# Split of the source-index load, move of the row-offset scaling to the scalar engine, and piecewise centring and scaling of the wide late gather units

A Trainium2 kernel in raw Bass, reviewed for correctness before it was run.

## The reference

~~~python
import numpy as np
import jax
import jax.numpy as jnp
def _softmax(x, axis=-1):
    return jax.nn.softmax(x, axis=axis)
def _gelu(x):
    return jax.nn.gelu(x, approximate=True)
def _silu(x):
    return jax.nn.silu(x)
def _sigmoid(x):
    return jax.nn.sigmoid(x)
def _layernorm(x, axis=-1, eps=1e-05):
    m = jnp.mean(x, axis=axis, keepdims=True)
    v = jnp.var(x, axis=axis, keepdims=True)
    return (x - m) / jnp.sqrt(v + eps)
def _scatter_add(tgt, idx, src, axis=0):
    return tgt.at[idx].add(src)
def _segment_sum(src, seg, n):
    return jax.ops.segment_sum(src, seg, n)
kernel_name = 'mk_gnn_preln_d1_gnn_r64_02fad3'
def setup_inputs(seed: int=0):
    np.random.seed(seed)
    _w = jnp.asarray
    def _rec_inputs():
        import jax
        import jax.numpy as jnp
        _gk = jax.random.key(seed)
        x = -0.000929 + 1 * jax.random.normal(jax.random.fold_in(_gk, 1), (100000, 32), jnp.float32)
        src = jax.random.randint(jax.random.fold_in(_gk, 2), (25000,), 0, 100000, jnp.int32)
        dst = jax.random.randint(jax.random.fold_in(_gk, 3), (25000,), 0, 100000, jnp.int32)
        _o = jnp.argsort(dst, stable=True)
        src = src[_o]
        dst = dst[_o]
        edge_attr_4 = 0.00086875 + 0.999764 * jax.random.normal(jax.random.fold_in(_gk, 11), (25000, 4), jnp.float32)
        edge_attr_8 = jax.random.uniform(jax.random.fold_in(_gk, 12), (25000, 8), jnp.float32, 0.0, 1)
        return (x, src, dst, edge_attr_4, edge_attr_8)
    x, src, dst, edge_attr_4, edge_attr_8 = _rec_inputs()
    def _L0_gnn_setup():
        import jax, jax.numpy as jnp
        import numpy as np
        N = 512
        E = 8192
        MUL = 8
        NB = 8
        HR = 64
        NTP = 4 * MUL * MUL
        AVG_NEI = 16.0
        INV_SQRT3 = 1.0 / np.sqrt(3.0)
        ALPHA = 1.0 / np.sqrt(2.0 * MUL)
        key = jax.random.key(seed)
        ks = jax.random.split(key, 12)
        h = jax.random.normal(ks[0], (N, 4 * MUL), jnp.float32)
        edge_index = jax.random.randint(ks[1], (2, E), 0, N)
        edge_sh = jax.random.normal(ks[2], (E, 4), jnp.float32)
        edge_radial = jax.random.uniform(ks[3], (E, NB), jnp.float32)
        def lin(k, fi, fo):
            return (jax.random.normal(k, (fi, fo), jnp.float32) / np.sqrt(fi)).astype(jnp.float32)
        W1 = lin(ks[4], NB, HR)
        b1 = jnp.zeros((HR,), jnp.float32)
        W2 = lin(ks[5], HR, HR)
        b2 = jnp.zeros((HR,), jnp.float32)
        W3 = lin(ks[6], HR, NTP)
        b3 = jnp.zeros((NTP,), jnp.float32)
        Ws = jax.random.normal(ks[7], (MUL, MUL), jnp.float32)
        Wv = jax.random.normal(ks[8], (MUL, MUL), jnp.float32)
        return dict(h=h, edge_index=edge_index, edge_sh=edge_sh, edge_radial=edge_radial, n_atoms=N, W1=W1, b1=b1, W2=W2, b2=b2, W3=W3, b3=b3, Ws=Ws, Wv=Wv)
    _L0_gnn_all = _L0_gnn_setup()
    _L0_gnn_in = {k: v for k, v in _L0_gnn_all.items() if k in ('W1', 'b1', 'W2', 'b2', 'W3', 'b3', 'Ws', 'Wv')}
    del _L0_gnn_all
    return {'x': x, 'src': src, 'dst': dst, 'edge_attr_4': edge_attr_4, 'edge_attr_8': edge_attr_8, 'L0_gnn_W1': _L0_gnn_in['W1'], 'L0_gnn_b1': _L0_gnn_in['b1'], 'L0_gnn_W2': _L0_gnn_in['W2'], 'L0_gnn_b2': _L0_gnn_in['b2'], 'L0_gnn_W3': _L0_gnn_in['W3'], 'L0_gnn_b3': _L0_gnn_in['b3'], 'L0_gnn_Ws': _L0_gnn_in['Ws'], 'L0_gnn_Wv': _L0_gnn_in['Wv']}
def reference(x, src, dst, edge_attr_4, edge_attr_8, L0_gnn_W1, L0_gnn_b1, L0_gnn_W2, L0_gnn_b2, L0_gnn_W3, L0_gnn_b3, L0_gnn_Ws, L0_gnn_Wv):
    import jax
    import jax.numpy as jnp
    def _L0_gnn_ref(h, edge_index, edge_sh, edge_radial, n_atoms, W1, b1, W2, b2, W3, b3, Ws, Wv):
        import jax, jax.numpy as jnp
        import numpy as np
        N = 512
        E = 8192
        MUL = 8
        NB = 8
        HR = 64
        NTP = 4 * MUL * MUL
        AVG_NEI = 16.0
        INV_SQRT3 = 1.0 / np.sqrt(3.0)
        ALPHA = 1.0 / np.sqrt(2.0 * MUL)
        src, dst = (edge_index[0], edge_index[1])
        x = jax.nn.silu(edge_radial @ W1 + b1)
        x = jax.nn.silu(x @ W2 + b2)
        tpw = x @ W3 + b3
        P = MUL * MUL
        W00 = tpw[:, 0 * P:1 * P].reshape(-1, MUL, MUL)
        W110 = tpw[:, 1 * P:2 * P].reshape(-1, MUL, MUL)
        W01 = tpw[:, 2 * P:3 * P].reshape(-1, MUL, MUL)
        W10 = tpw[:, 3 * P:4 * P].reshape(-1, MUL, MUL)
        hs = h[:, :MUL]
        hv = h[:, MUL:].reshape(-1, MUL, 3)
        hs_e = hs[src]
        hv_e = hv[src]
        sh0 = edge_sh[:, 0]
        sh1 = edge_sh[:, 1:4]
        m0 = ALPHA * (jnp.einsum('eu,euw->ew', hs_e * sh0[:, None], W00) + INV_SQRT3 * jnp.einsum('eui,ei,euw->ew', hv_e, sh1, W110))
        m1 = ALPHA * (jnp.einsum('eu,ei,euw->ewi', hs_e, sh1, W01) + jnp.einsum('eui,euw->ewi', hv_e * sh0[:, None, None], W10))
        messages = jnp.concatenate([m0, m1.reshape(-1, 3 * MUL)], axis=-1)
        agg = jax.ops.segment_sum(messages, dst, num_segments=n_atoms) / np.sqrt(AVG_NEI)
        self0 = hs @ Ws / np.sqrt(MUL)
        self1 = jnp.einsum('nui,uw->nwi', hv, Wv) / np.sqrt(MUL)
        h_self = jnp.concatenate([self0, self1.reshape(-1, 3 * MUL)], axis=-1)
        return h_self + agg
    edge_index = jnp.stack([src, dst])
    h = jnp.maximum(_layernorm(x, axis=-1), 0.0)
    x = x + _L0_gnn_ref(h, edge_index, edge_attr_4, edge_attr_8, 100000, L0_gnn_W1, L0_gnn_b1, L0_gnn_W2, L0_gnn_b2, L0_gnn_W3, L0_gnn_b3, L0_gnn_Ws, L0_gnn_Wv)
    return x
_drawn_inputs = setup_inputs
def setup_inputs(seed=0):
    import zlib
    import numpy as np
    out = dict(_drawn_inputs(seed))
    spreads = {'L0_gnn_b1': (0.0, 0.8), 'L0_gnn_b2': (0.0, 2.0), 'L0_gnn_b3': (0.0, 2.0)}
    factors = {'edge_attr_4': 3.787,
     'edge_attr_8': 8.0,
     'L0_gnn_W1': 4.731,
     'L0_gnn_W2': 4.337,
     'L0_gnn_W3': 3.972,
     'L0_gnn_Ws': 8.0,
     'L0_gnn_Wv': 6.018}
    for name, (base, spread) in spreads.items():
        noise = np.random.default_rng([zlib.crc32(name.encode()), seed]).standard_normal(out[name].shape)
        drawn = base * np.exp(spread * noise) if base else spread * noise
        out[name] = jnp.asarray(drawn.astype(out[name].dtype))
    for name, factor in factors.items():
        out[name] = (out[name] * factor).astype(out[name].dtype)
    return out
~~~

## The kernel before

This version passed the check below.

Parts that the change does not touch are left out, as marked.

~~~python
import itertools
import numpy as np
import concourse.bass as bass
from concourse import mybir
from contextlib import ExitStack
def gnn_layer(nc, x, src, dst, edge_sh, edge_radial, W1, b1, W2, b2, W3, b3, Ws, Wv, out):
    f32, bf16, i32, u8 = mybir.dt.float32, mybir.dt.bfloat16, mybir.dt.int32, mybir.dt.uint8
    ALU = mybir.AluOpType
    ACT = mybir.ActivationFunctionType
    X = mybir.AxisListType.X
    ds = bass.ds
    P = 128
    N, D = x.shape
    E = src.shape[0]
    MUL = Ws.shape[0]
    NB, HR = W1.shape
    NTP = W3.shape[1]
    EPS = 1e-5
    SCALE = float(1.0 / np.sqrt(2.0 * MUL) / np.sqrt(16.0))
    INV_SQRT3 = float(1.0 / np.sqrt(3.0))
    SELF = float(1.0 / np.sqrt(MUL))
    R = 16
    FULL = N // (P * R)
    CH = [(c * P * R, P, R) for c in range(FULL)]
    rest = N - FULL * P * R
    R2 = rest // P // 4 * 4
    CH.append((FULL * P * R, P, R2))
    P3 = (rest - R2 * P) // 4
    CH.append((FULL * P * R + R2 * P, P3, 4))
    NCH = len(CH)
    XS = 8
    DBODY = 8
    DLOOP = FULL // DBODY
    T = E // P
    TAIL = E - T * P
    UT, BT = 8, 4
    NU = T // UT
    NQ = 2 * NU + 1
    assert T + 1 == NU * UT + BT and TAIL > 0
    EARLY = NU // 2
    assert EARLY * 4 == FULL
    GT, RT, RA = 10, 14, 3
    G1 = T + 1 - RT
    G2 = G1 + RA
    EW = UT * NB
    GF = EARLY * GT
    PASSES = NU // 2
    LATE_UNITS = [range(GF, GF + 30), range(GF + 30, G1), range(G1, NU * UT), range(NU * UT, T + 1)]
    LATE = len(LATE_UNITS)
    GW = max(len(tiles) for tiles in LATE_UNITS)
    CENTRED = {0: EARLY, 1: EARLY + 1, PASSES - 3: EARLY + 2}
    SCALED = {0: EARLY - 1, 1: EARLY, 2: EARLY + 1, PASSES - 2: EARLY + 2}
    DR = D + 1
    BW = BT * P
    NS = 4
    er_main = edge_radial[0:T * P, :].rearrange("(p t) k -> p (t k)", p=P)
    sh_main = edge_sh[0:T * P, :].rearrange("(p t) k -> p (t k)", p=P)
    dst_main = dst[0:T * P].rearrange("(p t) -> p t", p=P)
    src_main = src[0:T * P].rearrange("(p t) -> p t", p=P)
    src_tail = src[T * P:E].rearrange("(n a) -> n a", a=1)
    ctx = ExitStack()
    with ctx:
        def sb(name, shape, dt=f32):
            return ctx.enter_context(nc.sbuf_tensor(name, shape, dt))
        def sem(name):
            return ctx.enter_context(nc.semaphore(name))
# ... lines 67 to 137 left out
        ps = ctx.enter_context(nc.psum_tensor("ps", [P, 8 * 512], f32))
        def bank(b, n=1):
            return ps[:, b * 512:(b + n) * 512]
        psXT = [bank(0), bank(1)]
        psXC = [bank(2), bank(3)]
        psY = [bank(4), bank(5)]
        psV = [bank(6)[:, 0:R], bank(6)[:, R:2 * R]]
        psTP = [bank(0, 2), bank(2, 2)]
        psMLP = bank(7)
        psER = bank(6)[:, 0:P]
        nsum = bank(7)[:, 0:2 * R].rearrange("p (k r) -> p k r", k=2)
        gsum_ps = bank(7)[:, 2 * R:2 * R + GT]
        grstd_ps = bank(7)[:, 2 * R + GT:2 * R + 2 * GT]
        psDT = bank(4)
        psSUM = bank(5)[:, 0:BT * DR]
        names = """selfw_zero zeroed w_loaded selfw_loaded selfw_scaled selfw_placed pool_const dve_const b3_split b3_placed
            spare_stored landed dst_pad dst_loaded dst_cast sh_loaded
            xsum_done xc_done xT_ready xT_copied xc_ready rs_done v_ready y_ready std_done rstd_done y_scaled o_done
            gsum_done gc_done gsq_done gvar_done gstd_done grstd_done h_done
            erT_ready erT_copied l1_ready x1_done l2_ready x2_done
            dot_done coef_done tp_ready prod_done red_done outer_done msg_done
            dcol_done dT_ready sq_done eq_done first_done idxf_done idx_done
            sum_ready sums_done scattered scattered_next scattered_last idxc_done carry_done er_loaded rows_at dve_zero b3_scaled""".split()
        s = {n: sem(n) for n in names}
        x_loaded = [sem(f"x_loaded{i}") for i in range(XS)]
        stored = [sem(f"stored{i}") for i in range(XS)]
        src_loaded, row_loaded = sem("src_loaded"), sem("row_loaded")
        gathered = [sem(f"gathered{i}") for i in range(EARLY)]
        gathered_late = [sem(f"gathered_late{i}") for i in range(2)]
        gathered_row = [sem(f"gathered_row{i}") for i in range(RT)]
        def rows(ap, c, base):
            _, p, r = CH[min(base, NCH - 1)]
            r0 = c * (P * R) if base < FULL else CH[base][0]
            return ap[ds(r0, p * r), :].rearrange("(p r) d -> p (r d)", p=p), p, r * D
        x_bytes = x.bitcast(u8).rearrange("n d -> (n d)").rearrange("(a n) -> a n", a=1)
        block = ctx.enter_context(nc.Block(no_gpsimd_drain=True))
        @block.sync
        def _(sp):
            def load_x(c, base):
                if base >= XS:
                    sp.wait_ge(s["o_done"], c - XS + 1)
                v, p, n = rows(x, c, base)
                sp.dma_start(xin[0:p, base % XS, 0:n], v).then_inc(x_loaded[base % XS], 16)
            sp.dma_start(src_all[:, 0:T], src_main).then_inc(src_loaded, 16)
            for c in range(2):
                load_x(c, c)
            sp.wait_ge(s["selfw_zero"], 1)
            sp.dma_start(wself32[0:MUL, 0:MUL], Ws).then_inc(s["selfw_loaded"], 16)
            for i in range(3):
                with nc.allow_non_contiguous_dma(reason="64 weights"):
                    sp.dma_start(wself32[MUL + i:D:3, MUL + i:D:3], Wv).then_inc(s["selfw_loaded"], 16)
            for c in range(2, 4):
                load_x(c, c)
            sp.dma_start(row_i[:, 0:(RT - 1) * P].rearrange("a (p t) -> a p t", p=P),
                         src[0:T * P].rearrange("(a p t) -> a p t", a=1, p=P)[:, :, G1:T]).then_inc(row_loaded, 16)
            sp.dma_start(row_i[:, (RT - 1) * P:(RT - 1) * P + TAIL], src[T * P:E].rearrange("(a n) -> a n", a=1))\
              .then_inc(row_loaded, 16)
            sp.wait_ge(s["selfw_scaled"], 1)
            for g in range(4):
                sp.dma_start(wself[g * D:(g + 1) * D, g * D:(g + 1) * D], wself32[:, :]).then_inc(s["selfw_placed"], 16)
            sp.wait_ge(s["zeroed"], 1)
            for k in range(4):
                sp.wait_ge(s["xT_ready"], k + 1)
                load_x(k + 4, k + 4)
                if k == 0:
                    for h in range(2):
                        sp.dma_start(b3raw[:, h * NTP:(h + 1) * NTP], b3.rearrange("(a n) -> a n", a=1)).then_inc(s["w_loaded"], 16)
                        sp.dma_start(w3raw[h * HR:(h + 1) * HR, h * NTP:(h + 1) * NTP], W3).then_inc(s["w_loaded"], 16)
                if k == 1:
                    for h in range(2):
                        sp.dma_start(w2blk[h * HR:(h + 1) * HR, h * HR:(h + 1) * HR], W2).then_inc(s["w_loaded"], 16)
                        sp.dma_start(b1col[h * HR:(h + 1) * HR, :], b1.rearrange("(n a) -> n a", a=1)).then_inc(s["w_loaded"], 16)
                        sp.dma_start(b2col[h * HR:(h + 1) * HR, :], b2.rearrange("(n a) -> n a", a=1)).then_inc(s["w_loaded"], 16)
                if k == 2:
                    sp.dma_start(dst_i[:, 0:T], dst_main).then_inc(s["dst_loaded"], 16)
                    sp.dma_start(sh_all[:, 0:T * 4], sh_main).then_inc(s["sh_loaded"], 16)
                for t in (2 * k, 2 * k + 1):
                    pair, half = t // BT * 2 + t % 2, t % BT // 2
                    sp.dma_start(w1big[t * NB:(t + 1) * NB, pair, half * HR:(half + 1) * HR], W1)\
                      .then_inc(s["w_loaded"], 16)
            sp.dma_start(er_all[:, 0:T * NB], er_main).then_inc(s["er_loaded"], 16)
            sp.dma_start(er_all[0:TAIL, T * NB:(T + 1) * NB], edge_radial[T * P:E, :]).then_inc(s["er_loaded"], 16)
            sp.dma_start(sh_all[0:TAIL, T * 4:T * 4 + 4], edge_sh[T * P:E, :]).then_inc(s["sh_loaded"], 16)
            sp.wait_ge(s["dst_pad"], 1)
            sp.dma_start(dst_i[0:TAIL, T:T + 1], dst[T * P:E].rearrange("(n a) -> n a", a=1)).then_inc(s["dst_loaded"], 16)
            sp.dma_start(out[N:N + BT * P, :].rearrange("(p r) d -> p (r d)", p=P), spare0[:, :]).then_inc(s["spare_stored"], 16)
            late_rows = iter([(t, p) for t in range(G2, T + 1) for p in range(P if t < T else TAIL)])
            OF_ROWS = (RT - 1) * P + TAIL
            offsets = []
            def gather_rows(count):
                for t, p in itertools.islice(late_rows, count):
                    o = (t - G1) * P + p
                    if o % 32 == 0:
                        _, offsets[:] = nc.values_load_multi_w_load_instructions(
                            row_at[0:1, o:min(o + 32, OF_ROWS)], engines=[mybir.EngineType.SP], min_val=0, max_val=(N - 1) * D * 4,
                            skip_runtime_bounds_check_because="src holds rows of x")
                    sp.dma_start(xg[p:p + 1, t * D:(t + 1) * D].bitcast(u8), x_bytes[:, ds(offsets[o % 32], D * 4)])\
                      .then_inc(gathered_row[t - G1], 16)
            sp.wait_ge(s["rows_at"], 1)
            gather_rows(16)
            for c in range(XS, NCH):
                load_x(c, c)
                if c < FULL:
                    gather_rows(7)
            gather_rows(P * RT)
        @block.gpsimd
        def _(pool):
            pool.memset(ident[:, :], 0.0).then_inc(s["pool_const"], 1)
            pool.wait_ge(s["pool_const"], 1)
            pool.affine_select(out=ident[:, :], in_=ident[:, :], compare_op=ALU.not_equal, fill=1.0, base=0,
                               pattern=[[-1, P]], channel_multiplier=1).then_inc(s["pool_const"], 1)
            pool.iota(rank_w[:, :], pattern=[[1, 1]], base=(127 + 63) << 23, channel_multiplier=-(1 << 23))\
                .then_inc(s["pool_const"], 1)
            pool.iota(trash_i[:, :], pattern=[[P, BT]], base=N, channel_multiplier=1).then_inc(s["pool_const"], 1)
            pool.iota(dst_i[:, T:T + 1], pattern=[[1, 1]], base=N + (BT - 1) * P, channel_multiplier=1)\
                .then_inc(s["dst_pad"], 1)
            def gather(t):
                signal = gathered[t // GT] if t < GF else gathered_late[int(t >= GF + 30)]
                pool.indirect_dma_start(xg[:, t * D:(t + 1) * D], None, x,
                                        bass.IndirectOffsetOnAxis(ap=src_all[:, t:t + 1], axis=0)).then_inc(signal, 16)
            pool.wait_ge(src_loaded, 16)
            for t in range(G1):
                gather(t)
            def scatter(q, k):
                def tile(a, signal):
                    pool.indirect_dma_start(out, bass.IndirectOffsetOnAxis(ap=idx_i[:, k % NS, a:a + 1], axis=0),
                                            sums[:, k % NS, a * DR:a * DR + D], None, compute_op=ALU.add)\
                        .then_inc(signal, 16)
                pool.wait_ge(s["idx_done"], q + 1)
                if k != 0:
                    pool.wait_ge(s["scattered"], q * 32)
                tile(3, s["scattered"])
                if k != 0:
                    pool.wait_ge(s["scattered_next"], q * 16)
                tile(2, s["scattered"])
                if k != 0:
                    pool.wait_ge(s["scattered_last"], q * 16)
                pool.nop(nofuse=True).then_inc(s["landed"], 1)
                tile(1, s["scattered_next"])
                tile(0, s["scattered_last"])
            for k in range(XS):
                pool.wait_ge(stored[k], 16 * len(range(k, NCH, XS)))
            pool.wait_ge(s["spare_stored"], 16)
            for q in range(NQ):
                scatter(q, q)
            pool.wait_ge(s["scattered"], NQ * 32)
            pool.wait_ge(s["scattered_next"], NQ * 16)
            pool.wait_ge(s["scattered_last"], NQ * 16)
        @block.scalar
        def _(act):
            def copy_xT(c, base):
                _, p, r = CH[base]
                n = r // 4 * P if base >= FULL else R * D
                act.wait_ge(s["xT_ready"], c + 1)
                if base >= 4:
                    act.wait_ge(s["xc_ready"], c - 3)
                act.activation(xTs[:, base // 2 % 2, 0:n], psXT[0][:, 0:n], ACT.Copy).then_inc(s["xT_copied"], 2)
            def relu_square(c, base):
                _, p, r = CH[base]
                n = r // 4 * P if base >= FULL else R * D
                if base % 2 == 0:
                    act.wait_ge(s["xc_ready"], c + 1)
# ... lines 300 to 316 left out
            def feat_square(n, w):
                act.wait_ge(s["gc_done"], n + 1)
                act.activation(gsq[:, 0:w * D], gc[:, 0:w * D], ACT.Square).then_inc(s["gsq_done"], 1)
            def feat_std(n, w):
                act.wait_ge(s["gvar_done"], n + 1)
# ... lines 322 to 325 left out
            def mlp_in(u, k):
                act.wait_ge(s["erT_ready"], u + 1)
                if k > 0:
                    act.wait_ge(s["l1_ready"], u)
                act.activation(erT[:, :], psER[0:EW, :] if k > 0 else psMLP[0:EW, 0:P], ACT.Copy).then_inc(s["erT_copied"], 1)
            def mlp_one(u, k, w=4 * P):
                act.wait_ge(s["l1_ready"], u + 1)
# ... lines 333 to 340 left out
            def dst_col(q, k):
                if k >= NS:
                    act.wait_ge(s["sq_done"], q - NS + 2)
                act.activation(dcol[:, k % NS, :], dst_f[:, ds(q * BT, BT)], ACT.Copy).then_inc(s["dcol_done"], 1)
            rows_of_tiles = iter([(t, p) for t in range(G1, G2) for p in range(P)])
            offsets = []
            def gather_rows(count):
                for t, p in itertools.islice(rows_of_tiles, count):
                    if p % 32 == 0:
                        o = (t - G1) * P + p
                        _, offsets[:] = nc.values_load_multi_w_load_instructions(
                            row_at[0:1, o:o + 32], engines=[mybir.EngineType.Activation], min_val=0, max_val=(N - 1) * D * 4,
                            skip_runtime_bounds_check_because="src holds rows of x")
                    act.dma_start(xg[p:p + 1, t * D:(t + 1) * D].bitcast(u8), x_bytes[:, ds(offsets[p % 32], D * 4)])\
                       .then_inc(gathered_row[t - G1], 16)
            def store(c, base):
                act.wait_ge(s["o_done"], c + 1)
                v, p, n = rows(out, c, base)
                act.dma_start(v, oc[0:p, base % XS, 0:n]).then_inc(stored[base % XS], 16)
            def node_step(c, base, i):
                if base < NCH and base % 2 == 0:
                    copy_xT(c, base)
                if 1 <= base <= NCH:
                    relu_square(c - 1, base - 1)
                if 2 <= base <= NCH + 1:
                    node_std(c - 2, base - 2)
                if base >= 4:
                    store(c - 4, base - 4)
                n = 2 * i + base % 8 // 4 - 1
                if base % 4 == 1 and base >= 9:
                    feat_std(n - 1, GT)
                if base % 4 == 3 and base >= 7:
                    feat_square(n, GT)
                if base == FULL:
                    act.wait_ge(s["dst_cast"], 1)
                    for q in range(3):
                        dst_col(q, q)
            for k in range(DBODY):
                node_step(k, k, 0)
                if k == 7:
                    act.wait_ge(s["b3_split"], 1)
                    act.dma_start(b3rows[1:2, :], b3mid[:, :]).then_inc(s["b3_placed"], 16)
                    act.dma_start(b3rows[2:3, :], b3lo[:, :]).then_inc(s["b3_placed"], 16)
            with act.Fori(1, DLOOP) as i:
                for k in range(DBODY):
                    node_step(i * DBODY + k, k + DBODY, i)
            for c in range(FULL, NCH + 2):
                node_step(c, c, DLOOP)
            def copy_sums(q, k):
                act.wait_ge(s["sum_ready"], q + 1)
                if k >= NS:
                    act.wait_ge(s["landed"], q - NS + 2)
                act.activation(sums[:, k % NS, :], psSUM, ACT.Copy).then_inc(s["sums_done"], 1)
            def dst_square(q, k):
                act.wait_ge(s["dT_ready"], q + 1)
                act.wait_ge(s["dcol_done"], q + 1)
                if k >= 1:
                    act.wait_ge(s["eq_done"], q)
                if k >= 1:
                    act.activation(csq[:, 0:2 * P], psDT[:, 2 * P:BW], ACT.Square, bias=dcol[:, (k - 1) % NS, 0:1], scale=-1.0)
                    act.activation(csq[:, 2 * P:3 * P], psDT[:, 3 * P:BW], ACT.Square, bias=dcol[:, (k - 1) % NS, 1:2],
                                   scale=-1.0)
                for b in range(BT):
                    m = act.activation(dsq[:, b * BW:b * BW + (BT - b) * P], psDT[:, b * P:BW], ACT.Square,
                                       bias=dcol[:, k % NS, b:b + 1], scale=-1.0)
                m.then_inc(s["sq_done"], 1)
            def dst_equal(q, k):
# ... lines 408 to 413 left out
                act.activation(e.rearrange("p (b n) -> p b n", b=BT)[:, :, 0:P],
                               dsq[:, :].rearrange("p (b n) -> p b n", b=BT)[:, :, 0:P], ACT.Relu,
                               bias=onecol[:, :], scale=-4.0)
                if k >= 1:
                    for a, o in ((0, slice(0, 2 * P)), (1, slice(2 * P, 3 * P))):
                        act.activation(ceq[:, k % 2, o], csq[:, o], ACT.Relu, bias=onecol[:, :], scale=-4.0,
                                       accum_out=ccnt[:, (k - 1) % NS, a:a + 1])
                if k >= 1:
# ... lines 422 to 428 left out
            for c in range(NCH - 2, NCH):
                store(c, c)
            act.wait_ge(s["rows_at"], 1)
            mlp_in(0, 0)
            mlp_one(0, 0)
# ... lines 434 to 439 left out
            def width(n):
                return GT if n < EARLY else len(LATE_UNITS[n - EARLY])
            def edge_pass(v, first, last, roots=None, squares=None):
                for h in range(2):
                    u, k = 2 * v + h, (h if first else h + 4)
# ... lines 445 to 481 left out
        def _(pe):
# ... lines 483 to 526 left out
            def er_turn(u, k):
# ... lines 528 to 530 left out
                if k == 0:
                    pe.wait_ge(s["er_loaded"], 32)
                    pe.wait_ge(s["xc_done"], NCH - 1)
                    pe.wait_ge(s["h_done"], EARLY - 1)
                    pe.transpose(psMLP[0:EW, 0:P], rows_in, ident[:, :]).then_inc(s["erT_ready"], 1)
                    return
# ... lines 537 to 645 left out
        def _(dve):
# ... lines 647 to 669 left out
            dve.wait_ge(s["pool_const"], 2)
            dve.tensor_tensor(center[:, :], center[:, :], ident[:, :], ALU.add).then_inc(s["dve_const"], 1)
            def scale_weights():
                dve.wait_ge(s["w_loaded"], 16 * (2 + 8 + UT))
# ... lines 674 to 696 left out
            def row_sums(c, base):
                _, p, r = CH[base]
                dve.wait_ge(x_loaded[base % XS], loaded_count(c, base))
                dve.tensor_reduce(nsum[0:p, base // 2 % 2, 0:r], xin[0:p, base % XS, 0:r * D].rearrange("p (r d) -> p r d", d=D),
                                  X, ALU.add).then_inc(s["xsum_done"], 2)
            def centre_rows(c, base):
                _, p, r = CH[base]
# ... lines 704 to 707 left out
                dve.scalar_tensor_tensor(out=xc[0:p, k, 0:r * D].rearrange("p (r d) -> p r d", d=D),
                                         in0=nsum[0:p, k, 0:r].rearrange("p (r a) -> p r a", a=1).to_broadcast([p, r, D]),
                                         scalar=-1.0 / D, in1=xin[0:p, base % XS, 0:r * D].rearrange("p (r d) -> p r d", d=D),
                                         op0=ALU.mult, op1=ALU.add).then_inc(s["xc_done"], 2)
            def loaded_count(c, base):
                return 16 * (c // XS + 1)
            def node_rstd(c, base):
                _, p, r = CH[base]
                dve.wait_ge(s["std_done"], c + 1)
                dve.reciprocal(nrstd[0:p, base % 2, 0:r], nstd[0:p, base % 2, 0:r]).then_inc(s["rstd_done"], 1)
            def node_scale(c, base):
                _, p, r = CH[base]
                dve.wait_ge(s["y_ready"], c + 1)
                dve.wait_ge(s["rstd_done"], c + 1)
                y = psY[base % 2][0:p, 0:r * D].rearrange("p (r d) -> p r d", d=D)
                dve.tensor_tensor(y, y, nrstd[0:p, base % 2, 0:r].rearrange("p (r a) -> p r a", a=1).to_broadcast([p, r, D]),
                                  ALU.mult).then_inc(s["y_scaled"], 1)
            def node_add(c, base):
                _, p, r = CH[base]
                dve.wait_ge(s["y_scaled"], c + 1)
                if base >= XS:
                    dve.wait_ge(stored[base % XS], store_count(c, base))
                dve.tensor_tensor(oc[0:p, base % XS, 0:r * D], psY[base % 2][0:p, 0:r * D], xin[0:p, base % XS, 0:r * D],
                                  ALU.add).then_inc(s["o_done"], 1)
            def store_count(c, base):
                return 16 * (c // XS)
            def gathered_rows(t0, w):
                return xg[:, ds(t0 * D, w * D)].rearrange("p (t d) -> p t d", d=D)
            def feat_sum(n, t0, w, sums_of=gsum):
                dve.tensor_reduce(sums_of[:, 0:w], gathered_rows(t0, w), X, ALU.add).then_inc(s["gsum_done"], 1)
            def feat_centre(n, t0, w, sums_of=gsum):
                dve.wait_ge(s["gsum_done"], n + 1)
                if n > 0:
                    dve.wait_ge(s["h_done"], n)
                dve.scalar_tensor_tensor(out=gc[:, 0:w * D].rearrange("p (t d) -> p t d", d=D),
                                         in0=sums_of[:, 0:w].rearrange("p (t a) -> p t a", a=1).to_broadcast([P, w, D]),
                                         scalar=-1.0 / D, in1=gathered_rows(t0, w), op0=ALU.mult, op1=ALU.add)\
                   .then_inc(s["gc_done"], 1)
            def feat_var(n, w):
                dve.wait_ge(s["gsq_done"], n + 1)
                dve.tensor_reduce(gvar[:, 0:w], gsq[:, 0:w * D].rearrange("p (t d) -> p t d", d=D), X, ALU.add)\
                   .then_inc(s["gvar_done"], 1)
            def feat_rstd(n, w, rstd=grstd):
                dve.wait_ge(s["gstd_done"], n + 1)
                dve.reciprocal(rstd[:, 0:w], gstd[:, 0:w]).then_inc(s["grstd_done"], 1)
            def feat_scale(n, t0, w, rstd=grstd):
                dve.wait_ge(s["grstd_done"], n + 1)
                dve.scalar_tensor_tensor(out=h_all[:, ds(t0 * D, w * D)].rearrange("p (t d) -> p t d", d=D),
                                         in0=gc[:, 0:w * D].rearrange("p (t d) -> p t d", d=D), scalar=0.0,
                                         in1=rstd[:, 0:w].rearrange("p (t a) -> p t a", a=1).to_broadcast([P, w, D]),
                                         op0=ALU.max, op1=ALU.mult).then_inc(s["h_done"], 1)
            def node_step(c):
                base, n = c, (c - 6) // 4 if c % 4 == 2 else (c - 4) // 4
                ahead = base % 2 == 1 and base + 2 < NCH
                out_too = 2 <= base <= NCH + 1
                centring = base % 4 == 2 and base >= 6
                scaling = centring and base >= 10
                if ahead:
                    row_sums(c + 2, base + 2)
                sums_of = gsum_ps if n < EARLY - 1 else gsum
                if scaling:
                    feat_rstd(n - 1, GT, grstd_ps)
                if centring:
                    dve.wait_ge(gathered[n], 16 * GT)
                    feat_sum(n, n * GT, GT, sums_of)
                if out_too:
                    node_rstd(c - 2, base - 2)
                if scaling:
                    feat_scale(n - 1, (n - 1) * GT, GT, grstd_ps)
                if base % 4 == 0 and base >= 8:
                    feat_var(n - 1, GT)
                if ahead:
                    centre_rows(c + 2, base + 2)
                if out_too:
                    node_scale(c - 2, base - 2)
                if centring:
                    feat_centre(n, n * GT, GT, sums_of)
                if out_too:
                    node_add(c - 2, base - 2)
            row_sums(1, 1)
            centre_rows(1, 1)
            dve.wait_ge(s["selfw_loaded"], 64)
            dve.tensor_scalar(wself32[:, :], wself32[:, :], SELF, None, ALU.mult).then_inc(s["selfw_scaled"], 1)
            for k in range(DBODY):
                node_step(k)
                if k == 3:
                    dve.wait_ge(row_loaded, 32)
                    dve.tensor_scalar(row_at[:, 0:(RT - 1) * P].rearrange("a (t p) -> a p t", p=P),
                                      row_i[:, 0:(RT - 1) * P].rearrange("a (p t) -> a p t", p=P), float(D * 4), None, ALU.mult)
                    dve.tensor_scalar(row_at[:, (RT - 1) * P:(RT - 1) * P + TAIL], row_i[:, (RT - 1) * P:(RT - 1) * P + TAIL],
                                      float(D * 4), None, ALU.mult).then_inc(s["rows_at"], 1)
                if k == 6:
                    scale_weights()
            dve.wait_ge(s["pool_const"], 4)
            dve.tensor_copy(trash[:, :], trash_i[:, :])
            rw = rank_w[:, :].bitcast(f32)
            dve.tensor_scalar(rank_max[:, :], rw, 2.5, None, ALU.mult)
            for k in range(2):
                for b in range(BT):
                    dve.tensor_copy(msg[:, k, b, D:DR], rw)
            dve.wait_ge(s["dst_loaded"], 32)
            dve.tensor_copy(dst_f[:, :], dst_i[:, :]).then_inc(s["dst_cast"], 1)
            dve.wait_ge(s["dst_cast"], 1)
            dve.tensor_tensor(dmt_all[:, :].rearrange("p (q t) -> p q t", t=BT),
                              dst_f[:, :].rearrange("p (q t) -> p q t", t=BT),
                              trash[:, :].rearrange("p (a t) -> p a t", a=1).to_broadcast([P, NQ, BT]), ALU.subtract)
            for c in range(DBODY, NCH + 2):
                node_step(c)
            def coefs(u, k, w=UT):
                t0 = u * UT
                hs = h_all[:, ds(t0 * D, w * D)].rearrange("p (t d) -> p t d", d=D)[:, :, 0:MUL]
                hv = h_all[:, ds(t0 * D, w * D)].rearrange("p (t d) -> p t d", d=D)[:, :, MUL:D]
                sh = sh_all[:, ds(t0 * 4, w * 4)].rearrange("p (t k) -> p t k", k=4)
                c = coef[:, k % 2, 0:w, :]
                dp = dotp[:, 0:w * 24].rearrange("p (t u i) -> p t u i", u=MUL, i=3)
                dve.tensor_tensor(dp, hv.rearrange("p t (u i) -> p t u i", i=3),
                                  sh[:, :, 1:4].rearrange("p t (a i) -> p t a i", a=1).to_broadcast([P, w, MUL, 3]),
                                  ALU.mult)
                m = dve.tensor_tensor(c[:, :, 0:MUL], hs, sh[:, :, 0:1].to_broadcast([P, w, MUL]), ALU.mult)
                m.then_inc(s["dot_done"], 1)
                dve.tensor_tensor(c[:, :, 3 * MUL:6 * MUL].rearrange("p t (i u) -> p t i u", i=3),
                                  hv.rearrange("p t (u i) -> p t i u", i=3),
                                  sh[:, :, 0:1].rearrange("p t (a i) -> p t a i", a=1).to_broadcast([P, w, 3, MUL]),
                                  ALU.mult)
                dve.tensor_copy(c[:, :, 2 * MUL:3 * MUL], hs)
                dve.wait_ge(s["dot_done"], u + 1)
                dve.tensor_reduce(c[:, :, MUL:2 * MUL], dp, X, ALU.add).then_inc(s["coef_done"], 1)
            def index_rank(q, k):
                dve.wait_ge(s["sums_done"], q + 1)
                rank = sums[:, k % NS, :].rearrange("p (t d) -> p t d", d=DR)[:, :, D]
                dve.scalar_tensor_tensor(out=first[:, :], in0=rank, scalar=rank_max[:, :], in1=dmt_all[:, ds(q * BT, BT)],
                                         op0=ALU.is_lt, op1=ALU.mult).then_inc(s["first_done"], 1)
            def index_later(q, k):
                dve.wait_ge(s["eq_done"], q + 1)
                dve.wait_ge(s["first_done"], q + 1)
                dve.scalar_tensor_tensor(out=idx_f[:, :], in0=lcnt[:, k % NS, :], scalar=0.5, in1=first[:, :],
                                         op0=ALU.is_lt, op1=ALU.mult).then_inc(s["idxf_done"], 1)
            def index_carry(q, k):
                dve.wait_ge(s["idxf_done"], q + 1)
                dve.scalar_tensor_tensor(out=carry[:, k % 2, :, :],
                                         in0=idx_f[:, 0:2].rearrange("p (t a) -> p t a", a=1).to_broadcast([P, 2, D]), scalar=-0.5,
                                         in1=sums[:, k % NS, 0:2 * DR].rearrange("p (t d) -> p t d", d=DR)[:, :, 0:D],
                                         op0=ALU.is_lt, op1=ALU.mult).then_inc(s["carry_done"], 1)
                dve.wait_ge(s["eq_done"], q + 2)
                dve.wait_ge(s["carry_done"], q + 1)
                dve.scalar_tensor_tensor(out=idx_f[:, 0:2], in0=ccnt[:, k % NS, :], scalar=0.5, in1=idx_f[:, 0:2],
                                         op0=ALU.is_lt, op1=ALU.mult).then_inc(s["idxc_done"], 1)
            def index_out(q, k, last=False):
                if last:
                    dve.wait_ge(s["idxf_done"], q + 1)
                else:
                    dve.wait_ge(s["idxc_done"], q + 1)
                dve.tensor_tensor(idx_i[:, k % NS, :], idx_f[:, :], trash[:, :], ALU.add).then_inc(s["idx_done"], 1)
            def products(q, k, u):
                r = k % 2
# ... lines 863 to 877 left out
            def sum_vectors(q, k):
                dve.wait_ge(s["prod_done"], q + 1)
                dve.tensor_reduce(red[:, :, :, :], prod[:, :, 128:384].rearrange("p t (g w u) -> p t g w u", u=MUL, w=MUL),
                                  X, ALU.add).then_inc(s["red_done"], 1)
            def sum_scalars(q, k):
                if k >= 2:
# ... lines 884 to 893 left out
            def vectors(q, k):
                dve.wait_ge(s["outer_done"], q + 1)
                dve.tensor_tensor(msg[:, k % 2, :, MUL:D].rearrange("p t (w i) -> p t w i", i=3),
                                  outer[:, :, :].rearrange("p t (w i) -> p t w i", i=3),
                                  red[:, :, 1:4, :].rearrange("p t i w -> p t w i"), ALU.add).then_inc(s["msg_done"], 1)
            dve.wait_ge(s["sh_loaded"], 32)
            def late_landed(n):
# ... lines 901 to 903 left out
                else:
                    for t in tiles:
                        dve.wait_ge(gathered_row[t - G1], 16 * (P if t < T else TAIL))
            def unit(n):
                return (n * GT, GT) if n < EARLY else (LATE_UNITS[n - EARLY][0], len(LATE_UNITS[n - EARLY]))
            def edge_pass(v, first):
                scaled, centred = SCALED.get(v), CENTRED.get(v)
                for h in range(2):
                    u, ku = 2 * v + h, (h if first else h + 4)
                    dve.wait_ge(s["h_done"], EARLY - 1 + len([w for w in SCALED if w < v + h]))
                    coefs(u, ku)
                    if first and h == 1:
# ... lines 916 to 961 left out
            feat_scale(n, *unit(n))
            dve.wait_ge(s["h_done"], EARLY + LATE)
            coefs(NU, NU, BT)
            products(q, q, NU)
# ... lines 966 to 972 left out
_INS = ["x", "src", "dst", "edge_attr_4", "edge_attr_8", "L0_gnn_W1", "L0_gnn_b1", "L0_gnn_W2", "L0_gnn_b2",
        "L0_gnn_W3", "L0_gnn_b3", "L0_gnn_Ws", "L0_gnn_Wv"]
def kernel(**inputs):
# ... lines 976 to 981 left out
    for name in _INS:
        a = _np.ascontiguousarray(inputs[name])
        arrays[f"in_{name}_dram"] = a
        args.append(nc.dram_tensor(f"in_{name}_dram", a.shape, _mybir.dt.from_np(a.dtype), kind="ExternalInput").ap())
    n, d = inputs["x"].shape
    spare = 4 * 128
    args.append(nc.dram_tensor("out_dram", (n + spare, d), _mybir.dt.float32, kind="ExternalOutput").ap())
# ... lines 989 to 992 left out
~~~

## The change

The first gathers should start sooner, so the first four columns of `src_all` arrive in their own small DMA with its own semaphore, and only the later gathers wait for the rest. The multiplication that turns row numbers into byte offsets moves from the vector engine to the scalar engine, one node step earlier, which takes work off the busier engine. The centring and scaling of gather units wider than ten tiles is cut into pieces of five tiles. A long two-input vector instruction then no longer holds the SBUF port shared with GpSimd for its whole length.

~~~diff
--- before.py
+++ after.py
@@ -41,8 +41,9 @@
     assert EARLY * 4 == FULL
     GT, RT, RA = 10, 14, 3
     G1 = T + 1 - RT
     G2 = G1 + RA
+    FIRST = 4
     EW = UT * NB
     GF = EARLY * GT
     PASSES = NU // 2
     LATE_UNITS = [range(GF, GF + 30), range(GF + 30, G1), range(G1, NU * UT), range(NU * UT, T + 1)]
@@ -160,9 +161,9 @@
             sum_ready sums_done scattered scattered_next scattered_last idxc_done carry_done er_loaded rows_at dve_zero b3_scaled""".split()
         s = {n: sem(n) for n in names}
         x_loaded = [sem(f"x_loaded{i}") for i in range(XS)]
         stored = [sem(f"stored{i}") for i in range(XS)]
-        src_loaded, row_loaded = sem("src_loaded"), sem("row_loaded")
+        src_first, src_loaded, row_loaded = sem("src_first"), sem("src_loaded"), sem("row_loaded")
         gathered = [sem(f"gathered{i}") for i in range(EARLY)]
         gathered_late = [sem(f"gathered_late{i}") for i in range(2)]
         gathered_row = [sem(f"gathered_row{i}") for i in range(RT)]
         def rows(ap, c, base):
@@ -177,9 +178,10 @@
                 if base >= XS:
                     sp.wait_ge(s["o_done"], c - XS + 1)
                 v, p, n = rows(x, c, base)
                 sp.dma_start(xin[0:p, base % XS, 0:n], v).then_inc(x_loaded[base % XS], 16)
-            sp.dma_start(src_all[:, 0:T], src_main).then_inc(src_loaded, 16)
+            sp.dma_start(src_all[:, 0:FIRST], src_main[:, 0:FIRST]).then_inc(src_first, 16)
+            sp.dma_start(src_all[:, FIRST:T], src_main[:, FIRST:]).then_inc(src_loaded, 16)
             for c in range(2):
                 load_x(c, c)
             sp.wait_ge(s["selfw_zero"], 1)
             sp.dma_start(wself32[0:MUL, 0:MUL], Ws).then_inc(s["selfw_loaded"], 16)
@@ -254,10 +256,12 @@
             def gather(t):
                 signal = gathered[t // GT] if t < GF else gathered_late[int(t >= GF + 30)]
                 pool.indirect_dma_start(xg[:, t * D:(t + 1) * D], None, x,
                                         bass.IndirectOffsetOnAxis(ap=src_all[:, t:t + 1], axis=0)).then_inc(signal, 16)
-            pool.wait_ge(src_loaded, 16)
+            pool.wait_ge(src_first, 16)
             for t in range(G1):
+                if t == FIRST:
+                    pool.wait_ge(src_loaded, 16)
                 gather(t)
             def scatter(q, k):
                 def tile(a, signal):
                     pool.indirect_dma_start(out, bass.IndirectOffsetOnAxis(ap=idx_i[:, k % NS, a:a + 1], axis=0),
@@ -376,8 +380,15 @@
                     for q in range(3):
                         dst_col(q, q)
             for k in range(DBODY):
                 node_step(k, k, 0)
+                if k == 2:
+                    whole = (RT - 1) * P
+                    act.wait_ge(row_loaded, 32)
+                    act.activation(row_at[:, 0:whole].rearrange("a (t p) -> a p t", p=P),
+                                   row_i[:, 0:whole].rearrange("a (p t) -> a p t", p=P), ACT.Copy, scale=float(D * 4))
+                    act.activation(row_at[:, whole:whole + TAIL], row_i[:, whole:whole + TAIL], ACT.Copy, scale=float(D * 4))\
+                       .then_inc(s["rows_at"], 1)
                 if k == 7:
                     act.wait_ge(s["b3_split"], 1)
                     act.dma_start(b3rows[1:2, :], b3mid[:, :]).then_inc(s["b3_placed"], 16)
                     act.dma_start(b3rows[2:3, :], b3lo[:, :]).then_inc(s["b3_placed"], 16)
@@ -732,18 +743,21 @@
             def store_count(c, base):
                 return 16 * (c // XS)
             def gathered_rows(t0, w):
                 return xg[:, ds(t0 * D, w * D)].rearrange("p (t d) -> p t d", d=D)
+            def parts(w):
+                return [(0, w)] if w <= GT else [(a, min(5, w - a)) for a in range(0, w, 5)]
             def feat_sum(n, t0, w, sums_of=gsum):
                 dve.tensor_reduce(sums_of[:, 0:w], gathered_rows(t0, w), X, ALU.add).then_inc(s["gsum_done"], 1)
             def feat_centre(n, t0, w, sums_of=gsum):
                 dve.wait_ge(s["gsum_done"], n + 1)
                 if n > 0:
                     dve.wait_ge(s["h_done"], n)
-                dve.scalar_tensor_tensor(out=gc[:, 0:w * D].rearrange("p (t d) -> p t d", d=D),
-                                         in0=sums_of[:, 0:w].rearrange("p (t a) -> p t a", a=1).to_broadcast([P, w, D]),
-                                         scalar=-1.0 / D, in1=gathered_rows(t0, w), op0=ALU.mult, op1=ALU.add)\
-                   .then_inc(s["gc_done"], 1)
+                for a, n in parts(w):
+                    m = dve.scalar_tensor_tensor(out=gc[:, a * D:(a + n) * D].rearrange("p (t d) -> p t d", d=D),
+                                                 in0=sums_of[:, a:a + n].rearrange("p (t b) -> p t b", b=1).to_broadcast([P, n, D]),
+                                                 scalar=-1.0 / D, in1=gathered_rows(t0 + a, n), op0=ALU.mult, op1=ALU.add)
+                m.then_inc(s["gc_done"], 1)
             def feat_var(n, w):
                 dve.wait_ge(s["gsq_done"], n + 1)
                 dve.tensor_reduce(gvar[:, 0:w], gsq[:, 0:w * D].rearrange("p (t d) -> p t d", d=D), X, ALU.add)\
                    .then_inc(s["gvar_done"], 1)
@@ -751,12 +765,14 @@
                 dve.wait_ge(s["gstd_done"], n + 1)
                 dve.reciprocal(rstd[:, 0:w], gstd[:, 0:w]).then_inc(s["grstd_done"], 1)
             def feat_scale(n, t0, w, rstd=grstd):
                 dve.wait_ge(s["grstd_done"], n + 1)
-                dve.scalar_tensor_tensor(out=h_all[:, ds(t0 * D, w * D)].rearrange("p (t d) -> p t d", d=D),
-                                         in0=gc[:, 0:w * D].rearrange("p (t d) -> p t d", d=D), scalar=0.0,
-                                         in1=rstd[:, 0:w].rearrange("p (t a) -> p t a", a=1).to_broadcast([P, w, D]),
-                                         op0=ALU.max, op1=ALU.mult).then_inc(s["h_done"], 1)
+                for a, n in parts(w):
+                    m = dve.scalar_tensor_tensor(out=h_all[:, ds((t0 + a) * D, n * D)].rearrange("p (t d) -> p t d", d=D),
+                                                 in0=gc[:, a * D:(a + n) * D].rearrange("p (t d) -> p t d", d=D), scalar=0.0,
+                                                 in1=rstd[:, a:a + n].rearrange("p (t b) -> p t b", b=1).to_broadcast([P, n, D]),
+                                                 op0=ALU.max, op1=ALU.mult)
+                m.then_inc(s["h_done"], 1)
             def node_step(c):
                 base, n = c, (c - 6) // 4 if c % 4 == 2 else (c - 4) // 4
                 ahead = base % 2 == 1 and base + 2 < NCH
                 out_too = 2 <= base <= NCH + 1
@@ -789,14 +805,8 @@
             dve.wait_ge(s["selfw_loaded"], 64)
             dve.tensor_scalar(wself32[:, :], wself32[:, :], SELF, None, ALU.mult).then_inc(s["selfw_scaled"], 1)
             for k in range(DBODY):
                 node_step(k)
-                if k == 3:
-                    dve.wait_ge(row_loaded, 32)
-                    dve.tensor_scalar(row_at[:, 0:(RT - 1) * P].rearrange("a (t p) -> a p t", p=P),
-                                      row_i[:, 0:(RT - 1) * P].rearrange("a (p t) -> a p t", p=P), float(D * 4), None, ALU.mult)
-                    dve.tensor_scalar(row_at[:, (RT - 1) * P:(RT - 1) * P + TAIL], row_i[:, (RT - 1) * P:(RT - 1) * P + TAIL],
-                                      float(D * 4), None, ALU.mult).then_inc(s["rows_at"], 1)
                 if k == 6:
                     scale_weights()
             dve.wait_ge(s["pool_const"], 4)
             dve.tensor_copy(trash[:, :], trash_i[:, :])
~~~

## The check

The check is the build for the chip, then a run in the instruction-level simulator with its race detector on. The run must end, and the outputs must be finite and agree with the reference within bounds. The ways it can end:

A. it passes
B. a data race: two accesses to the same memory (SBUF, PSUM or DRAM) that nothing orders, a PSUM bank conflict among them
C. a semaphore race: a wait that different increments can meet, or an increment or clear that is not ordered with a wait and can change what the wait sees
D. deadlock or hang: instructions wait on each other for ever, whether the build finds the cycle, the simulator stops, or the run times out
E. NaN or inf turns up in an output or on the way
F. wrong values: finite, but they differ from the reference by more than the check allows
G. a read of memory that was never written or still holds another tile's data, or an access out of bounds
H. the build refuses the kernel: no space, an operand or instruction that the hardware rules do not allow, or a check of the builder such as low-precision accumulation
I. the chip stops the program with an error

## The review, before the run

Constants: T=195, TAIL=40, FULL=48, NCH=50, EARLY=12, G1=182, G2=185. The late units are 30, 32, 10 and 4 tiles wide.

**Row offsets on ACT (least trusted).** `row_i` is written by two SP DMAs, each adding 16 to `row_loaded`. ACT waits for 32, which only both together reach.
- The only inc of `rows_at` is now on the second activation, because the DVE block is removed. SP waits `rows_at` before its `gather_rows(16)`, and ACT waits it before the MLP work. One signal covering two instructions of one in-order engine is already the pattern for `dsq` (`m.then_inc(s["sq_done"], 1)`).
- Values: the largest is 99999 × 128 = 12,799,872, below 2^24, so fp32 arithmetic is exact and the int32 result needs no rounding. `max_val=(N - 1) * D * 4` still holds.
- `Copy` with an immediate scale is ScalarE's multiply by a constant. The Trainium skill's page "ScalarE: Activation LUTs" gives func(scale·in + bias) and lists that operation. The int32 operands on ACT are a form not seen elsewhere in the visible code.
- Shapes: output `a (t p) -> a p t` and input `a (p t) -> a p t` are both [1, 128, 13], the same views DVE used. The second piece is 40 columns on each side.

**Deadlock through the new ACT wait.** Before issuing the `row_i` loads, SP waits only for `selfw_zero`. Pool's opening is shown and does not signal it, so it likely comes from DVE's start. `load_x` 0 to 3 have no wait. ACT at k=2 needs `xT_ready` 3 and early PE results, none of which needs SP past `rows_at`. No cycle appears.

**Ordering lost by removing the DVE step.** SP's writes to `xg` used to follow DVE's fourth node step through `rows_at`. Any early DVE clearing of the tail column must still precede them. SP itself waits `zeroed` and `xT_ready` up to 4. Odd chunks are centred by DVE after its setup, so DVE's opening work is still ordered before SP's row gathers. ACT's own row gathers cover tiles 182 to 184, all full.

**Split index load.** `src_first` and `src_loaded` each get one increment of 16. The DMAs cover columns 0:4 and 4:195, disjoint, and 191 columns match on both sides. The last dimension stays contiguous. Tiles 0 to 3 read their columns after `src_first`. The `t == FIRST` wait precedes tile 4 and covers tiles 4 to 181. Other columns being written meanwhile is no overlap; `dst_i` already has its pad column and main load in flight together. One more semaphore makes about 113, within the 256 on the core, of which some are reserved.

**Piecewise centre and scale.** `parts(30)` gives six pieces of 5. `parts(32)` gives six of 5 and one `(30, 2)`. Widths 10 and 4 stay whole. Pieces tile the range with no gap or overlap.
- The loop variable `n` shadows the unit number, but the `gsum_done`, `h_done` and `grstd_done` waits all come before the loop and nothing reads `n` after it.
- Each unit still adds exactly one to `gc_done` and one to `h_done`, on the last piece. `h_done` therefore still reaches EARLY + LATE = 16.
- ACT reads all of `gc` after `gc_done`. Earlier pieces finish first on the same engine, the reliance `coefs` already makes with `coef_done`.
- Reuse of `gc`: unit n's centring waits `h_done` n, after the previous unit's square and scale. Pieces of `feat_scale` read `gc` and write `h_all`, so they do not depend on one another.
- Offsets `(t0 + a) * D`, `sums_of[:, a:a + n]` and `rstd[:, a:a + n]` use the same origin. All pieces start at partition 0, so no cross-quadrant pair arises.

**PSUM and numerics.** The new ACT work touches no PSUM. `gsum_ps` and `grstd_ps` are used only at width 10, so their instructions are unchanged. Splitting an elementwise operation changes no value, and the reductions remain whole. SBUF allocation is unchanged.

Remaining doubt: a left-out alias of `row_i`, or a builder or simulator quirk with int32 activations.

A 91%, B 3%, C 1%, D 1%, E 0.5%, F 1.5%, G 0.5%, H 1.2%, I 0.3%.

Forecast: A

## The result

The version passed the check. It also gave the right result on a Trainium2 chip.

## Which parts matter

Each of these was run through the same check:

- the change without its part at lines 258 to 260 (from `pool.wait_ge(src_loaded, 16)`) of the kernel before: passed the check
- the change without its part at lines 755 to 798 (from `dve.scalar_tensor_tensor(out=h_all[:, ds(t0 * D, w * D)].rearrange("p `) of the kernel before: failed with a data race ("RaceCondition: Single-core race (core 0) / READ(row_at) without proper synchronization with prior op WRITE(row_at) which is DVE instruction #40, but this READ is only synchronized with DVE instructions through #31. / Prior Instruction I-10582 : DVE TensorScalarPtr wait:S[row_loaded]>=32 out=[dt.int32@row_at_set:[[1792, 1], [1, 128], [128, 13]]] in=[dt.int32@row_i_set:[[1792, 1], [1, 1664]], 128] op0=AluOpType.mult reverse0=False op1=AluOpType.bypass reverse1=False apply_transpose=False is_tensor_scalar_addr=False is_scalar_tensor_tensor=False is_tensor_t")

## Why

**One producer for `row_at`.** The offsets are now made by two scalar-engine instructions after `act.wait_ge(row_loaded, 32)`. Two SP loads add 16 each, so that value needs both. The only signal is `.then_inc(s["rows_at"], 1)` on the second activation. SP waits `sp.wait_ge(s["rows_at"], 1)` before its first `gather_rows(16)`. The scalar engine has its own `act.wait_ge(s["rows_at"], 1)` before `mlp_in(0, 0)`.

The two halves of this move must go together, and a run shows it for one half. With the part at lines 755 to 798 left out, the vector engine keeps its `if k == 3:` block while the scalar engine has the new one. Two engines then write `row_at`, and two increments feed `rows_at`. A reader waiting for 1 can be released by the scalar engine's increment alone.

The check stopped with "READ(row_at) without proper synchronization with prior op WRITE(row_at) which is DVE instruction #40, but this READ is only synchronized with DVE instructions through #31". The named writer carries `wait:S[row_loaded]>=32` and the multiplier 128, which fits the first `tensor_scalar` of the old block. That left-out part also held the cutting of `feat_scale`, but the race names `row_at`, so the doubled writer explains the failure.

**The offsets' values.** The largest is 99999 × 128 = 12,799,872, below 2^24 = 16,777,216, so an fp32 multiply is exact. With a row pitch that is not a power of two, a product past 2^24 could round an offset (not run).

**The new wait on the scalar engine.** In SP's code the `row_i` loads come after `sp.wait_ge(s["selfw_zero"], 1)` and before `sp.wait_ge(s["selfw_scaled"], 1)`. None of the x loads ahead of them waits on `o_done`, because those have `base < XS`. The run ended, so the scalar engine's wait at `k == 2` closes no cycle. Placing it ahead of work that SP needed in order to issue those loads would have closed one (not run).

**Piecewise centring and scaling.** `parts(30)` is six pieces of five, `parts(32)` is six of five and one of two, and widths 10 and 4 stay whole. The pieces cover each range once. The signal stands outside the loop, as `m.then_inc(s["gc_done"], 1)` and `m.then_inc(s["h_done"], 1)`, so each unit still adds one.

With the signal inside the loop, a 30-tile unit would add six. Later waits such as `act.wait_ge(s["gc_done"], n + 1)` could then pass before `gc` was written (not run). The loop variable `n` hides the unit number, but every wait that uses the unit number comes before the loop.

**The split index load.** The two loads write columns 0:4 and 4:195 of `src_all`. Pool waits `src_first` before tile 0 and `src_loaded` before tile 4. With the part at lines 258 to 260 left out, of these two semaphores Pool waits only for `src_loaded`, before tile 0, and nothing shown waits for `src_first`. That variant passed.

So, with `src_loaded` waited for before tile 0, the check passes without the `src_first` wait. It accepted the second load's signal as enough for the first load's columns. The run does not say by what rule. The opposite slip, waiting for `src_first` alone before all 182 gathers, was not run.

**Not settled.** No run isolates the cutting of `feat_centre` or of `feat_scale`. The start of the vector engine's code is left out, so whatever it may write into `xg` before SP's row gathers rests on the whole version's pass. No timing is shown, so any gain is unknown.

## On a chip

The whole version gave the right result on a Trainium2 chip, but the variant without the `src_first` wait is known only from the simulator. The Trainium skill's page "DMA: Bandwidth & Descriptors" says completion is not FIFO per issuing engine and that the ordering an author has is the DMA's own completion semaphore. That variant's pass is therefore no general licence to wait on a later load, although both loads here span 128 partitions and by that page would use all 16 engines.

## The review in hindsight

The forecast was right. The deciding step was "The only inc of `rows_at` is now on the second activation, because the DVE block is removed." The review noted that the old block, with its writes and its increment, is gone. The run that put the old block back failed with a race on exactly `row_at`.

The piecewise part was closed with counts: one increment per unit, so `h_done` still reaches 16, and the shadowed `n` was traced to its waits. The int32 activation was named as the least familiar form and left as a small doubt, with exactness worked out at 12,799,872. The pass and the chip result remove that doubt for these operands.

The `src_first` wait was checked by column ranges, which was enough. The review did not ask whether the check would notice its absence, and the run shows that it does not when `src_loaded` is waited for before every gather. This does not weaken the verdict.

## What to carry to other kernels

When a producer moves from one engine to another, search for the old writer and the old increment: if both remain, a reader waiting for 1 can be released by the wrong one, and here the check reported a data race on the buffer. When one vector-engine instruction is cut into pieces, check that the semaphore still counts one per unit, on the last piece, and that the pieces tile the range; this does not in general carry over to DMAs, which need not complete in issue order. When one load is split in two, wait for each load's own semaphore, or on a shared one for the value that needs both, because a simulator pass does not show that this wait is present.
